# A change to a kernel

A Trainium2 kernel in raw Bass. Each change is traced through the code before it is run; then its result is given, and at the end why.

## The inputs

From the reference program:

~~~python
kernel_name = 'mk_flamingo_gated_d1_seqx_r8_024e00'
~~~

The reference program's inputs, by name, type and shape:

~~~text
x: float32 [32, 56, 128]
ctx_1024: float32 [32, 1500, 128]
g_xattn: float32 [1]
g_ffn: float32 [1]
L0_xattn_Wq: float32 [128, 1024]
L0_xattn_Wk: float32 [128, 1024]
L0_xattn_Wv: float32 [128, 1024]
L0_xattn_Wo: float32 [1024, 128]
L0_ffn_gamma1: float32 [128]
L0_ffn_Wq: float32 [128, 128]
L0_ffn_bq: float32 [128]
L0_ffn_Wdown: float32 [128, 64]
L0_ffn_bdown: float32 [64]
L0_ffn_Wup: float32 [64, 256]
L0_ffn_bup: float32 [256]
L0_ffn_Wo: float32 [128, 128]
L0_ffn_bo: float32 [128]
L0_ffn_gamma2: float32 [128]
L0_ffn_Wg: float32 [128, 8]
L0_ffn_bg: float32 [8]
L0_ffn_We: float32 [8, 128, 128]
~~~

## The kernel

This version passes the check below. Parts that the changes do not touch are left out, as marked.

~~~python
from contextlib import ExitStack
import numpy as np
import concourse.bass as bass
from concourse import mybir
ALU = mybir.AluOpType
ACT = mybir.ActivationFunctionType
AX = mybir.AxisListType
F32 = mybir.dt.float32
BF16 = mybir.dt.bfloat16
S = 56
D = 128
NP = 16
G = 64
TG = G + S
T = 2 * S
GT = 2 * T
DK = 64
C = 8
NT = 14
FH = 16
FD = 8
E = 8
L = 64
HP = 10
HQ = 6
NC = 2
XB = 4
WARM_UP = 7
HIDE = -1e30
LN_EPS = 1e-5
RMS_EPS = 1e-6
H_EPS = LN_EPS * RMS_EPS / (1 + RMS_EPS)
H_SCALE = (128 / (1 + RMS_EPS)) ** 0.5
X2_SCALE = 128 ** 0.5
COL_G1, COL_G2, COL_GATES, COL_WQ, COL_WO, COL_WG, COL_BQ, COL_BO, COL_BG, COLS = 0, 1, 2, 4, 132, 260, 268, 396, 524, 532
def first_step(f):
    return (128 * (f + 1) + T - 1) // T
TILE_AT = {first_step(f): f for f in range(NT)}
LAST_STEP = first_step(NT - 1) + 2
PROJECT_AT = {t: [("qk"[t % 2], t // 2 + 1, n) for n in range(4)] for t in range(2, NP - 2)}
def bank_uses():
    uses, count, ys = {}, [0, 0], [0]
    def fill(name, b):
        count[b] += 1
        uses[name] = (b, count[b], ys[0] if b == 0 else 0)
    def fills(kind, g, which):
        for k in which:
            fill((kind, g, k), 1 - k % 2)
    def new_y(p):
        uses["y", p] = tuple(count)
        ys[0] += 1
# ... lines 52 to 68 left out
USES = bank_uses()
def build(nc, xp, x_t, ctx_t, wq, wk, wv, wo, fw, fup, fdn, fwe, out):
    with ExitStack() as stack:
        def sb(name, shape, dt=F32):
            return stack.enter_context(nc.sbuf_tensor(name, shape, dt))
        def two(name, shape, dt=F32):
            return [sb(f"{name}_{i}", shape, dt) for i in range(2)]
        def sem(name):
            return stack.enter_context(nc.semaphore(name))
        ps_a = stack.enter_context(nc.psum_tensor("ps_a", [128, 2, 512], F32))
        ps_b = stack.enter_context(nc.psum_tensor("ps_b", [128, 2, 512], F32))
        ps_c = stack.enter_context(nc.psum_tensor("ps_c", [128, 2, 512], F32))
        ps_e = stack.enter_context(nc.psum_tensor("ps_e", [128, 2, 512], F32))
        ident = sb("ident", [128, 128])
# ... lines 83 to 99 left out
        fwe_sb = sb("fwe_sb", [128, E, D])
# ... lines 101 to 105 left out
        gates = sb("gates", [128, 3])
# ... lines 107 to 121 left out
        exb = [sb(f"exb_{i}", [128, E + 2, D]) for i in range(XB)]
# ... lines 123 to 130 left out
        prod1 = sb("prod1", [128, FH, FH, FD])
        prod2 = sb("prod2", [128, FH, FD, FH])
# ... lines 133 to 138 left out
        x2 = two("x2", [128, D + 1])
        ssq = two("ssq", [128, 1])
        r2 = two("r2", [128, 1])
        x2T = two("x2T", [128, 128])
        glog = two("glog", [128, E])
        gmax = two("gmax", [128, 1])
        gexp = two("gexp", [128, E])
        gsum = two("gsum", [128, 1])
        ginv = two("ginv", [128, 1])
        gate = two("gate", [128, E])
        out_sb = two("out_sb", [128, D])
        loads = """wk0_in wk1_in wq0_in wq1_in cT0_in cT_in xT0_in xT_in xp0_in xp_in wv_in wo_in fw_in fup_in fdn_in fwe_in""".split()
        names = """consts mask_ready pads_zeroed
            wq_centred wqc_copied_act wqc_copied_dve up_made bias_copied w1_ready wx_made wx_ready wo_scaled
            bdb_ready experts_scaled g2_scaled gates_ready
            a0_full a1_full a0_free a1_free
            moments1 var1 rstd1_ready
            scores_made nmax_ready shifted probs_exp psum_ready prinv_ready norm_dve norm_pool
            p_lo p_hi pT_lo pT_hi y_made x1T_ready
            f1_made x1_copied nmean_ready dvar_ready centred var2 rstd2_ready qkv_ready kv_copied prod1_pool prod1_ready logit_ready
            lmax_ready lshift_ready e_ready esum_ready prod2_ready prod2_pool einv_ready oraw_ready onorm_ready
            o_turned oT_ready o_made x2_ready ssq_ready r2_ready x2_turned x2T_ready
            glog_made glog_ready gmax_ready gexp_ready ginv_ready gate_ready lo_made hi_made lo_ready hi_ready
            sum5 sum2 sum1 out_ready stored0 stored1""".split()
        s = {n: sem(n) for n in loads + names}
        a_full = (s["a0_full"], s["a1_full"])
        stored = (s["stored0"], s["stored1"])
        a_free = (s["a0_free"], s["a1_free"])
        def score_banks(p):
            return ps_c if p == 1 else ps_b
        block = stack.enter_context(nc.Block())
        @block.sync
        def _(sp):
            sp.dma_start(wk_sb[:, 0:4, :], wk[:, 0:512].rearrange("d (c f) -> d c f", c=4)).then_inc(s["wk0_in"], 16)
            sp.dma_start(cT[:, 0:GT + G - S], ctx_t[:, 0:GT + G - S]).then_inc(s["cT0_in"], 16)
            sp.dma_start(wq_sb[:, 0:4, :], wq[:, 0:512].rearrange("d (c f) -> d c f", c=4)).then_inc(s["wq0_in"], 16)
            sp.dma_start(xp_sb[:, 0:2, :], xp[:, 0:2, :]).then_inc(s["xp0_in"], 16)
            sp.dma_start(wv_sb[:, :, :], wv.rearrange("d (r n) -> d r n", r=2)).then_inc(s["wv_in"], 16)
            sp.dma_start(xT[:, GT:], x_t[:, GT:]).then_inc(s["xT_in"], 16)
            sp.dma_start(cT[:, GT + G - S:], ctx_t[:, GT + G - S:]).then_inc(s["cT_in"], 16)
            sp.dma_start(wo_sb[:, :, :], wo.rearrange("(c p) f -> p c f", c=C)).then_inc(s["wo_in"], 16)
            sp.dma_start(fw_sb[:, :], fw).then_inc(s["fw_in"], 16)
            sp.dma_start(fup_sb[0:L + 1, :], fup).then_inc(s["fup_in"], 16)
            sp.dma_start(fdn_sb[0:L, :], fdn).then_inc(s["fdn_in"], 16)
            sp.dma_start(xp_sb[:, 2:NP, :], xp[:, 2:NP, :]).then_inc(s["xp_in"], 16)
            sp.dma_start(fwe_sb[:, :, :], fwe.rearrange("e d f -> d e f")).then_inc(s["fwe_in"], 16)
            for f in range(NT):
                sp.wait_ge(s["out_ready"], f + 1)
                sp.dma_start(out[f * 128:(f + 1) * 128, :], out_sb[f % 2][:, :]).then_inc(stored[f % 2], 16)
            for b in range(2):
                sp.wait_ge(stored[b], 8 * NT)
        @block.gpsimd
        def _(pool):
            nc.gpsimd.memset(minus_half[:, :], -0.5)
            nc.gpsimd.memset(ident[:, :], 0.0).then_inc(s["consts"], 1)
            pool.wait_ge(s["consts"], 1)
            nc.gpsimd.affine_select(out=ident[:, :], in_=ident[:, :], compare_op=ALU.not_equal, fill=1.0,
                                    base=0, pattern=[[-1, 128]], channel_multiplier=1).then_inc(s["consts"], 1)
            nc.gpsimd.memset(hide[:, :], 0.0).then_inc(s["consts"], 1)
            pool.wait_ge(s["consts"], 3)
            nc.gpsimd.tensor_scalar(cmat[:, :], ident[:, :], 1.0 / D, 1.0, ALU.subtract, ALU.mult).then_inc(s["consts"], 1)
            for b in range(2):
                h = hide[b * G:(b + 1) * G, :]
# ... lines 202 to 208 left out
            def row_scales(lo, hi, n):
                pool.wait_ge(s["moments1"], hi)
                nc.gpsimd.tensor_scalar(ve1[:, lo:hi], mv1[:, lo:hi, 1], LN_EPS, float(DK), ALU.add, ALU.mult).then_inc(s["var1"], 1)
                pool.wait_ge(s["var1"], n)
                nc.gpsimd.tensor_tensor(rstd1[:, lo:hi], ve1[:, lo:hi], minus_half[:, lo:hi], ALU.pow).then_inc(s["rstd1_ready"], 1)
            def norm(p):
                pool.wait_ge(s["prinv_ready"], p + 1)
                pr = probs[p % 2]
                nc.gpsimd.tensor_tensor(pr[0:TG, NC:C, :, 0:S], pr[0:TG, NC:C, :, 0:S],
                                        prinv[p % 2][0:TG, NC:C, :].unsqueeze(3).to_broadcast([TG, C - NC, 2, S]),
                                        ALU.mult).then_inc(s["norm_pool"], 1)
            def products(f):
                pool.wait_ge(s["qkv_ready"], f + 1)
                if f > 0:
                    pool.wait_ge(s["logit_ready"], f)
                t = fqkv[f % 2]
                nc.gpsimd.tensor_tensor(
                    prod1[:, 0:HP, :, :],
                    t[:, D:2 * D].rearrange("p (g d) -> p g d", g=FH).unsqueeze(1).to_broadcast([128, HP, FH, FD]),
                    t[:, 0:HP * FD].rearrange("p (h d) -> p h d", h=HP).unsqueeze(2).to_broadcast([128, HP, FH, FD]),
                    ALU.mult).then_inc(s["prod1_pool"], 1)
            def weighted(f):
                pool.wait_ge(s["e_ready"], f + 1)
                if f > 0:
                    pool.wait_ge(s["oraw_ready"], f)
                nc.gpsimd.tensor_tensor(
                    prod2[:, 0:HQ, :, :],
                    e_sb[f % 2][:, 0:HQ, :].unsqueeze(2).to_broadcast([128, HQ, FD, FH]),
                    fqkv[f % 2][:, 2 * D:3 * D].rearrange("p (d g) -> p d g", d=FD).unsqueeze(1).to_broadcast([128, HQ, FD, FH]),
                    ALU.mult).then_inc(s["prod2_pool"], 1)
            def outputs(f):
# ... lines 240 to 250 left out
                nc.gpsimd.tensor_tensor(out_sb[f % 2][:, :], x[:, 0, :], x[:, 4, :], ALU.add).then_inc(s["out_ready"], 1)
            def first_scale(f):
                pool.wait_ge(s["dvar_ready"], f + 1)
                nc.gpsimd.tensor_tensor(ve2[f % 2][:, :], eps2[:, :], dvar[f % 2][:, :].to_broadcast([128, 2]), ALU.add).then_inc(s["var2"], 1)
                pool.wait_ge(s["var2"], f + 1)
                nc.gpsimd.tensor_tensor(rstd2[f % XB][:, :], ve2[f % 2][:, :], minus_half[:, 0:2], ALU.pow).then_inc(s["rstd2_ready"], 1)
            def second_scale(f):
                pool.wait_ge(s["ssq_ready"], f + 1)
                nc.gpsimd.tensor_tensor(r2[f % 2][:, :], ssq[f % 2][:, :], minus_half[:, 0:1], ALU.pow).then_inc(s["r2_ready"], 1)
            def gating(f):
                pool.wait_ge(s["ginv_ready"], f + 1)
                pool.wait_ge(s["r2_ready"], f + 1)
                nc.gpsimd.tensor_scalar(gate[f % 2][:, :], gexp[f % 2][:, :], ginv[f % 2][:, :], r2[f % 2][:, :],
                                        ALU.mult, ALU.mult).then_inc(s["gate_ready"], 1)
            row_scales(0, 2, 1)
            norm(0)
            norm(1)
            row_scales(2, NP, 2)
            for t in range(2, LAST_STEP + 2):
                fa, fb, fc, fd = (TILE_AT.get(t - k) for k in range(4))
                if fb is not None:
                    products(fb)
                if fd is not None:
                    outputs(fd)
                if fc is not None:
                    second_scale(fc)
                if t < NP:
                    norm(t)
                if fa is not None:
                    first_scale(fa)
                if fb is not None:
                    weighted(fb)
                if fc is not None:
                    gating(fc)
        @block.scalar
        def _(act):
            act.dma_start(wk_sb[:, 4:8, :], wk[:, 512:1024].rearrange("d (c f) -> d c f", c=4)).then_inc(s["wk1_in"], 16)
            act.dma_start(xT[:, 0:GT], x_t[:, 0:GT]).then_inc(s["xT0_in"], 16)
            act.dma_start(wq_sb[:, 4:8, :], wq[:, 512:1024].rearrange("d (c f) -> d c f", c=4)).then_inc(s["wq1_in"], 16)
            act.wait_ge(s["consts"], 1)
            nc.scalar.activation(junk[:, 0:1], minus_half[:, 0:1], ACT.Exp)
            def project(kind, g, k):
                b, n, _ = USES[kind, g, k]
                dst = qT[g % 2] if kind == "q" else kT
                act.wait_ge(a_full[b], n)
                if kind == "k" and k == 0 and g:
                    act.wait_ge(s["scores_made"], 2 * g)
                nc.scalar.copy(dst[:, 2 * k:2 * k + 2, :],
                               ps_a[:, b, 0:2 * GT].rearrange("p (c t) -> p c t", c=2)).then_inc(a_free[b], 1)
            def values(p, bt):
                b, n, _ = USES["v", p, bt]
                act.wait_ge(a_full[b], n)
                nc.scalar.copy(v_sb[p % 2][:, bt, :, :], ps_a[:, b, :].rearrange("p (c d) -> p c d", c=C)).then_inc(a_free[b], 1)
            def attended(p, half):
                b, n, _ = USES["o", p, half]
                act.wait_ge(a_full[b], n)
                nc.scalar.copy(aT[p % 2][:, 4 * half:4 * half + 4, :],
                               ps_a[:, b, 0:4 * T].rearrange("p (c t) -> p c t", c=4)).then_inc(a_free[b], 1)
            def exps(p):
                act.wait_ge(s["shifted"], p + 1)
                act.wait_ge(s["rstd1_ready"], 1 if p < 2 else 2)
                nc.scalar.activation(probs[p % 2][0:TG, :, :, 0:S].rearrange("p c r k -> p r c k"),
                                     score_banks(p)[0:TG, :, 0:C * S].rearrange("p r (c k) -> p r c k", c=C), ACT.Exp,
                                     scale=rstd1[0:TG, p:p + 1]).then_inc(s["probs_exp"], 1)
# ... lines 315 to 330 left out
            def kv_copy(f):
                act.wait_ge(s["qkv_ready"], f + 1)
                nc.scalar.copy(ps_e[:, f % 2, 2 * D:4 * D], fqkv[f % 2][:, D:3 * D]).then_inc(s["kv_copied"], 1)
            def head_exps(f):
                act.wait_ge(s["lshift_ready"], f + 1)
                nc.scalar.activation(e_sb[f % 2][:, :, :].rearrange("p h g -> p (h g)"), ps_e[:, f % 2, 0:2 * D], ACT.Exp,
                                     scale=float(FD) ** -0.5).then_inc(s["e_ready"], 1)
            def o_copy(f):
                act.wait_ge(s["o_turned"], f + 1)
                nc.scalar.copy(oT[f % 2][:, :], ps_c[:, 0, 0:128]).then_inc(s["oT_ready"], 1)
            def squares(f):
                if f == 0:
                    act.wait_ge(s["g2_scaled"], 1)
                act.wait_ge(s["x2_ready"], f + 1)
                nc.scalar.activation(junk[:, :], x2[f % 2][:, :], ACT.Square, accum_out=ssq[f % 2][:, :]).then_inc(s["ssq_ready"], 1)
                nc.scalar.activation(exb[f % XB][:, E, :], x2[f % 2][:, 0:D], ACT.Copy, scale=gates[:, 2:3])
            def x2_copy(f):
                act.wait_ge(s["x2_turned"], f + 1)
                nc.scalar.copy(x2T[f % 2][:, :], ps_c[:, 0, 128:256]).then_inc(s["x2T_ready"], 1)
            def gate_exps(f):
                act.wait_ge(s["gmax_ready"], f + 1)
                nc.scalar.activation(gexp[f % 2][:, :], glog[f % 2][:, :], ACT.Exp, bias=gmax[f % 2][:, :],
                                     accum_out=gsum[f % 2][:, :]).then_inc(s["gexp_ready"], 1)
            def experts(f, half):
                act.wait_ge(s["gate_ready"], f + 1)
                act.wait_ge(s["hi_made" if half else "lo_made"], f + 1)
                for e in range(4 * half, 4 * half + 4):
                    last = nc.scalar.activation(exb[f % XB][:, e, :], ps_c[:, half, e % 4 * D:(e % 4 + 1) * D],
                                                ACT.Copy, scale=gate[f % 2][:, e:e + 1])
                last.then_inc(s["hi_ready" if half else "lo_ready"], 1)
            for k in range(4):
                project("k", 0, k)
            act.wait_ge(s["wq_centred"], 1)
            nc.scalar.copy(wqc[:, 0:4, :], ps_e[:, 0, :].rearrange("p (c f) -> p c f", c=4)).then_inc(s["wqc_copied_act"], 1)
            for k in range(4):
                project("q", 0, k)
# ... lines 367 to 370 left out
            act.wait_ge(s["fw_in"], 16)
            nc.scalar.activation(gates[:, 0:2], fw_sb[:, COL_GATES:COL_GATES + 2], ACT.Tanh).then_inc(s["gates_ready"], 1)
            for k in range(4):
                project("q", 1, k)
# ... lines 375 to 378 left out
                project("k", 1, k)
            turned_probs(1)
            attended(0, 0)
            attended(0, 1)
            attended(1, 0)
            attended(1, 1)
            for t in range(2, LAST_STEP + 1):
                fa, fb, fc = (TILE_AT.get(t - k) for k in range(3))
                if fc is not None:
                    o_copy(fc)
                if t < NP:
                    exps(t)
                if fc is not None:
# ... lines 392 to 409 left out
                    attended(t, 1)
                if fc is not None:
                    experts(fc, 0)
                if fa is not None:
                    kv_copy(fa)
                if fc is not None:
                    experts(fc, 1)
        @block.vector
        def _(dve):
            for i in range(2):
                nc.vector.memset(probs[i][:, :, :, S:G], 0.0).then_inc(s["pads_zeroed"], 1)
                nc.vector.memset(x2[i][:, D:D + 1], RMS_EPS ** 0.5).then_inc(s["pads_zeroed"], 1)
                nc.vector.memset(eps2[:, i:i + 1], (D * LN_EPS, D * H_EPS)[i]).then_inc(s["pads_zeroed"], 1)
            dve.wait_ge(s["pads_zeroed"], 6)
            def rows(lo, hi):
                for p in range(lo, hi):
                    ins = nc.vector.bn_stats(st1[:, p, :], xp_sb[:, p, :])
                return ins
            def score_max(p):
                dve.wait_ge(s["scores_made"], p + 1)
                nc.vector.tensor_reduce(nmax[p % 2][0:TG, :, :], score_banks(p)[0:TG, :, 0:C * S].rearrange("p r (c k) -> p r c k", c=C),
                                        AX.X, ALU.max, negate=True).then_inc(s["nmax_ready"], 1)
            def prob_sums(p):
                dve.wait_ge(s["probs_exp"], p + 1)
                nc.vector.tensor_reduce(psums[p % 2][0:TG, :, :], probs[p % 2][0:TG, :, :, 0:S], AX.X, ALU.add).then_inc(s["psum_ready"], 1)
            def norm(p):
                dve.wait_ge(s["psum_ready"], p + 1)
                nc.vector.reciprocal(prinv[p % 2][0:TG, :, :], psums[p % 2][0:TG, :, :]).then_inc(s["prinv_ready"], 1)
                dve.wait_ge(s["prinv_ready"], p + 1)
                pr = probs[p % 2]
                nc.vector.tensor_tensor(pr[0:TG, 0:NC, :, 0:S], pr[0:TG, 0:NC, :, 0:S],
                                        prinv[p % 2][0:TG, 0:NC, :].unsqueeze(3).to_broadcast([TG, NC, 2, S]),
                                        ALU.mult).then_inc(s["norm_dve"], 1)
            def new_x1(p):
                dve.wait_ge(s["y_made"], p + 1)
                nc.vector.scalar_tensor_tensor(out=x1T[:, p * T:(p + 1) * T], in0=ps_a[:, 0, 0:T], scalar=gates[:, 0:1],
                                               in1=xT[:, p * T:(p + 1) * T], op0=ALU.mult, op1=ALU.add).then_inc(s["x1T_ready"], 1)
            def scaled_qkv(f):
                dve.wait_ge(s["rstd2_ready"], f + 1)
                nc.vector.scalar_tensor_tensor(out=fqkv[f % 2][:, :], in0=ps_e[:, f % 2, D:4 * D], scalar=rstd2[f % XB][:, 1:2],
                                               in1=bias[:, :], op0=ALU.mult, op1=ALU.add).then_inc(s["qkv_ready"], 1)
            def products(f):
                dve.wait_ge(s["kv_copied"], f + 1)
                nc.vector.tensor_tensor(
                    prod1[:, HP:FH, :, :],
                    ps_e[:, f % 2, 2 * D:3 * D].rearrange("p (g d) -> p g d", g=FH).unsqueeze(1).to_broadcast([128, FH - HP, FH, FD]),
                    fqkv[f % 2][:, HP * FD:D].rearrange("p (h d) -> p h d", h=FH - HP).unsqueeze(2).to_broadcast([128, FH - HP, FH, FD]),
                    ALU.mult).then_inc(s["prod1_ready"], 1)
            def logits(f):
                dve.wait_ge(s["prod1_ready"], f + 1)
                dve.wait_ge(s["prod1_pool"], f + 1)
                nc.vector.tensor_reduce(ps_e[:, f % 2, 0:2 * D].rearrange("p (h g) -> p h g", h=FH), prod1[:, :, :, :],
                                        AX.X, ALU.add).then_inc(s["logit_ready"], 1)
            def shifted_logits(f):
                lg = ps_e[:, f % 2, 0:2 * D].rearrange("p (h g) -> p h g", h=FH)
                dve.wait_ge(s["logit_ready"], f + 1)
                nc.vector.tensor_reduce(lmax[f % 2][:, :], lg, AX.X, ALU.max).then_inc(s["lmax_ready"], 1)
                dve.wait_ge(s["lmax_ready"], f + 1)
                nc.vector.tensor_tensor(lg, lg, lmax[f % 2][:, :].unsqueeze(2).to_broadcast([128, FH, FH]),
                                        ALU.subtract).then_inc(s["lshift_ready"], 1)
            def weighted(f):
                dve.wait_ge(s["e_ready"], f + 1)
                nc.vector.tensor_reduce(esum[f % 2][:, :], e_sb[f % 2][:, :, :], AX.X, ALU.add).then_inc(s["esum_ready"], 1)
                nc.vector.tensor_tensor(
                    prod2[:, HQ:FH, :, :],
                    e_sb[f % 2][:, HQ:FH, :].unsqueeze(2).to_broadcast([128, FH - HQ, FD, FH]),
                    ps_e[:, f % 2, 3 * D:4 * D].rearrange("p (d g) -> p d g", d=FD).unsqueeze(1).to_broadcast([128, FH - HQ, FD, FH]),
                    ALU.mult).then_inc(s["prod2_ready"], 1)
            def mixed_heads(f):
                dve.wait_ge(s["esum_ready"], f + 1)
                nc.vector.reciprocal(einv[f % 2][:, :], esum[f % 2][:, :]).then_inc(s["einv_ready"], 1)
                dve.wait_ge(s["prod2_ready"], f + 1)
                dve.wait_ge(s["prod2_pool"], f + 1)
                nc.vector.tensor_reduce(ps_e[:, f % 2, 0:D].rearrange("p (h d) -> p h d", h=FH), prod2[:, :, :, :],
                                        AX.X, ALU.add).then_inc(s["oraw_ready"], 1)
            def normed_heads(f):
                dve.wait_ge(s["oraw_ready"], f + 1)
                dve.wait_ge(s["einv_ready"], f + 1)
                nc.vector.tensor_tensor(onorm[f % 2][:, :].rearrange("p (h d) -> p h d", h=FH), ps_e[:, f % 2, 0:D].rearrange("p (h d) -> p h d", h=FH),
                                        einv[f % 2][:, :].unsqueeze(2).to_broadcast([128, FH, FD]), ALU.mult).then_inc(s["onorm_ready"], 1)
            def new_x2(f):
                dve.wait_ge(s["o_made"], f + 1)
                nc.vector.scalar_tensor_tensor(out=x2[f % 2][:, 0:D], in0=xc[f % XB][:, :], scalar=rstd2[f % XB][:, 0:1], in1=ps_c[:, 1, 0:D],
                                               op0=ALU.mult, op1=ALU.add).then_inc(s["x2_ready"], 1)
            def gate_logits(f):
                dve.wait_ge(s["glog_made"], f + 1)
                dve.wait_ge(s["r2_ready"], f + 1)
                nc.vector.scalar_tensor_tensor(out=glog[f % 2][:, :], in0=ps_c[:, 1, 256:256 + E], scalar=r2[f % 2][:, :],
                                               in1=fw_sb[:, COL_BG:COL_BG + E], op0=ALU.mult, op1=ALU.add).then_inc(s["glog_ready"], 1)
                dve.wait_ge(s["glog_ready"], f + 1)
                nc.vector.tensor_reduce(gmax[f % 2][:, :], glog[f % 2][:, :], AX.X, ALU.max, negate=True).then_inc(s["gmax_ready"], 1)
            def gate_sum(f):
                dve.wait_ge(s["gexp_ready"], f + 1)
                nc.vector.reciprocal(ginv[f % 2][:, :], gsum[f % 2][:, :]).then_inc(s["ginv_ready"], 1)
            dve.wait_ge(s["xp0_in"], 16)
            rows(0, 2).then_inc(s["moments1"], 1)
            dve.wait_ge(s["moments1"], 1)
            for p in range(2):
                ins = nc.vector.bn_aggr(mv1[:, p, :], st1[:, p, :])
            ins.then_inc(s["moments1"], 1)
            dve.wait_ge(s["wq_centred"], 2)
            nc.vector.tensor_copy(wqc[:, 4:8, :], ps_e[:, 1, :].rearrange("p (c f) -> p c f", c=4)).then_inc(s["wqc_copied_dve"], 1)
            score_max(0)
            score_max(1)
# ... lines 514 to 531 left out
            dve.wait_ge(s["wx_made"], 1)
            nc.vector.tensor_copy(wx[:, :], ps_e[:, 0, 0:3 * D]).then_inc(s["wx_ready"], 1)
            dve.wait_ge(s["moments1"], 3)
            for p in range(2, NP):
                ins = nc.vector.bn_aggr(mv1[:, p, :], st1[:, p, :])
            ins.then_inc(s["moments1"], 13)
            dve.wait_ge(s["gates_ready"], 1)
            new_x1(0)
            nc.vector.tensor_scalar(gates[:, 2:3], gates[:, 1:2], D ** 0.5, None, ALU.mult).then_inc(s["g2_scaled"], 1)
            nc.vector.tensor_scalar(g2_sb[:, :], fw_sb[:, COL_G2:COL_G2 + 1], X2_SCALE, None, ALU.mult).then_inc(s["g2_scaled"], 1)
            dve.wait_ge(s["g2_scaled"], 2)
            dve.wait_ge(s["gates_ready"], 1)
            dve.wait_ge(s["fwe_in"], 16)
            nc.vector.tensor_scalar(fwe_sb[:, :, :], fwe_sb[:, :, :], g2_sb[:, 0:1], gates[:, 1:2], ALU.mult, ALU.mult).then_inc(s["experts_scaled"], 1)
            for t in range(2, LAST_STEP + 1):
                fa, fb, fc = (TILE_AT.get(t - k) for k in range(3))
                if t < NP:
                    score_max(t)
                if fb is not None:
                    products(fb)
                if t <= NP:
# ... lines 553 to 564 left out
                    weighted(fb)
                if fc is not None:
                    gate_sum(fc)
                if fa is not None:
                    scaled_qkv(fa)
                if fb is not None:
                    mixed_heads(fb)
                    normed_heads(fb)
        @block.tensor
        def _(pe):
            pe.wait_ge(s["consts"], 2)
            for _n in range(WARM_UP):
                nc.tensor.matmul(ps_b[:, 0, 0:128], ident[:, :], ident[:, :], start=True, stop=True)
            def mm(o, lhsT, rhs, start=True, stop=True):
                return nc.tensor.matmul(o, lhsT, rhs, start=start, stop=stop, skip_group_check=True)
            def free_bank(b, n, ys):
                if n > 1:
                    pe.wait_ge(a_free[b], n - 1)
                if ys:
                    pe.wait_ge(s["x1T_ready"], ys)
            def project(kind, g, k):
                w, src = (wqc, xT) if kind == "q" else (wk_sb, cT)
                b, n, ys = USES[kind, g, k]
                free_bank(b, n, ys)
                for j in range(2):
                    ins = mm(ps_a[:, b, j * GT:(j + 1) * GT], w[:, 2 * k + j, :], src[:, g * GT:(g + 1) * GT])
                ins.then_inc(a_full[b], 1)
            def values(p, bt):
                b, n, ys = USES["v", p, bt]
                free_bank(b, n, ys)
                t0 = (2 * p + bt) * S
                for r in range(2):
                    ins = mm(ps_a[r * G:(r + 1) * G, b, :], cT[:, t0:t0 + G], wv_sb[:, r, :])
                ins.then_inc(a_full[b], 1)
            def scores(p):
                banks, q, k, t0 = score_banks(p), qT[p // 2 % 2], kT, p % 2 * T
                if p >= 2:
                    last = p if p > 2 else 1
                    pe.wait_ge(s["pT_lo"], last)
                    pe.wait_ge(s["pT_hi"], last)
                for bt, r in ((0, 0), (1, 1), (1, 0), (0, 1)):
                    rows = slice(r * G, r * G + S)
                    mm(banks[bt * G:(bt + 1) * G, r, 0:C * S], ident_b[rows, r * G:(r + 1) * G],
                       hide_b[rows, :, :].rearrange("p c k -> p (c k)"), stop=False)
                for ch in range(C):
                    for bt, r in ((0, 0), (1, 1), (1, 0), (0, 1)):
                        t = slice(t0 + bt * S, t0 + (bt + 1) * S)
                        ins = mm(banks[bt * G:bt * G + S, r, ch * S:(ch + 1) * S], q[r * G:(r + 1) * G, ch, t],
                                 k[r * G:(r + 1) * G, ch, t], start=False, stop=False)
                ins.then_inc(s["scores_made"], 1)
            def shift(p):
                pe.wait_ge(s["nmax_ready"], p + 1)
                for r in range(2):
                    ins = mm(score_banks(p)[0:TG, r, 0:C * S], ident_b[0:TG, 0:TG],
                             nmax[p % 2][0:TG, r, :].unsqueeze(2).to_broadcast([TG, C, S]), start=False)
                ins.then_inc(s["shifted"], 1)
# ... lines 621 to 628 left out
            def attend(p):
                pe.wait_ge(s["pT_lo"], p + 1)
                pe.wait_ge(s["pT_hi"], p + 1)
                for half in range(2):
                    b, n, ys = USES["o", p, half]
                    free_bank(b, n, ys)
                probs_t, v = probsT[p % 2], v_sb[p % 2]
                for ch in range(4):
                    for bt in range(2):
                        for half, r in ((0, 0), (0, 1), (1, 1), (1, 0)):
                            c, j = 4 * half + ch, half ^ r
                            ins = mm(ps_a[j * G:(j + 1) * G, USES["o", p, half][0], ch * T + bt * S:ch * T + (bt + 1) * S],
                                     v[r * G:r * G + S, bt, c, :], probs_t[r * G:r * G + S, c, bt * S:(bt + 1) * S])
                            if ch == 3 and bt == 1 and r == (0 if half else 1):
                                ins.then_inc(a_full[USES["o", p, half][0]], 1)
            def new_y(p):
                for b in range(2):
                    pe.wait_ge(a_free[b], USES["y", p][b])
                if p:
                    pe.wait_ge(s["x1T_ready"], p)
                for ch in range(C):
                    ins = mm(ps_a[:, 0, 0:T], wo_sb[:, ch, :], aT[p % 2][:, ch, :], start=(ch == 0), stop=(ch == C - 1))
                ins.then_inc(s["y_made"], 1)
            def first(f):
                pe.wait_ge(s["x1T_ready"], first_step(f))
                if f >= 2:
                    pe.wait_ge(s["onorm_ready"], f - 1)
                x = x1T[:, f * 128:(f + 1) * 128]
                nc.tensor.transpose(ps_e[:, f % 2, 0:D], x, ident[:, :])
                mm(ps_e[:, f % 2, D:4 * D], x, wx[:, :]).then_inc(s["f1_made"], 1)
            def turn_o(f):
                pe.wait_ge(s["onorm_ready"], f + 1)
                if f > 0:
                    pe.wait_ge(s["lo_ready"], f)
                nc.tensor.transpose(ps_c[:, 0, 0:128], onorm[f % 2][:, :], ident[:, :]).then_inc(s["o_turned"], 1)
            def new_o(f):
                if f > 0:
                    pe.wait_ge(s["hi_ready"], f)
                else:
                    pe.wait_ge(s["wo_scaled"], 2)
                mm(ps_c[:, 1, 0:D], ident[:, :], fw_sb[:, COL_BO:COL_BO + D], stop=False)
                pe.wait_ge(s["oT_ready"], f + 1)
                mm(ps_c[:, 1, 0:D], oT[f % 2][:, :], fw_sb[:, COL_WO:COL_WO + D], start=False).then_inc(s["o_made"], 1)
            def turn_x2(f):
                pe.wait_ge(s["x2_ready"], f + 1)
                nc.tensor.transpose(ps_c[:, 0, 128:256], x2[f % 2][:, 0:D], ident[:, :]).then_inc(s["x2_turned"], 1)
            def gate_logits(f):
                pe.wait_ge(s["x2T_ready"], f + 1)
                mm(ps_c[:, 1, 256:256 + E], x2T[f % 2][:, :], fwg_sb[:, :]).then_inc(s["glog_made"], 1)
            def expert_half(f, n):
                pe.wait_ge(s["glog_ready"], f + 1)
                mm(ps_c[:, n, :], x2T[f % 2][:, :], fwe_sb[:, n * 4:(n + 1) * 4, :].rearrange("p e f -> p (e f)")).then_inc(s["hi_made" if n else "lo_made"], 1)
            pe.wait_ge(s["cT0_in"], 16)
            for k in range(4):
                if k % 2 == 0:
                    pe.wait_ge(s["wk1_in" if k else "wk0_in"], 16)
                project("k", 0, k)
            pe.wait_ge(s["consts"], 4)
            for n in range(2):
                pe.wait_ge(s["wq1_in" if n else "wq0_in"], 16)
                mm(ps_e[:, n, :], cmat[:, :], wq_sb[:, 4 * n:4 * n + 4, :].rearrange("p c f -> p (c f)")).then_inc(s["wq_centred"], 1)
            pe.wait_ge(s["xT0_in"], 16)
            for k in range(4):
                if k % 2 == 0:
                    pe.wait_ge(s["wqc_copied_dve" if k else "wqc_copied_act"], 1)
                project("q", 0, k)
            pe.wait_ge(s["mask_ready"], 1)
# ... lines 696 to 713 left out
            pe.wait_ge(s["wqc_copied_dve"], 1)
            mm(ps_e[:, 0, 0:2 * D], fdn_sb[0:L, :], fup_sb[0:L, 0:2 * D]).then_inc(s["up_made"], 1)
            pe.wait_ge(s["bdb_ready"], 1)
            mm(ps_e[:, 1, 0:2 * D], bdb[0:L + 1, :], fup_sb[0:L + 1, 0:2 * D]).then_inc(s["up_made"], 1)
            for k in range(4):
                project("k", 1, k)
            turn_probs(1)
            attend(0)
            pe.wait_ge(s["w1_ready"], 1)
            mm(ps_e[:, 0, 0:3 * D], cmat[:, :], w1[:, :]).then_inc(s["wx_made"], 1)
            pe.wait_ge(s["wo_in"], 16)
            new_y(0)
            attend(1)
            for t in range(2, LAST_STEP + 1):
                fa, fc = TILE_AT.get(t), TILE_AT.get(t - 2)
                if t < NP:
                    scores(t)
                if t <= NP:
                    new_y(t - 1)
                if fc is not None:
                    turn_o(fc)
                if t < NP:
                    shift(t)
                if fc is not None:
                    new_o(fc)
                for fill in PROJECT_AT.get(t, ()):
                    project(*fill)
                if fa is not None:
                    if fa == 0:
                        pe.wait_ge(s["wx_ready"], 1)
                        pe.wait_ge(s["bias_copied"], 1)
# ... lines 745 to 756 left out
                        pe.wait_ge(s["experts_scaled"], 1)
                    expert_half(fc, 0)
                if t < NP:
                    attend(t)
                if fc is not None:
                    expert_half(fc, 1)
def kernel(**inputs):
    import concourse.bacc as bacc
    from concourse.bass_utils import run_bass_kernel_spmd
    def rows(a, n):
        return np.ascontiguousarray(np.broadcast_to(np.asarray(a).reshape(1, -1), (n, np.asarray(a).size)))
    i = {k: np.asarray(v) for k, v in inputs.items()}
    x = i["x"]
# ... lines 770 to 790 left out
    for name, a in laid.items():
        a = np.ascontiguousarray(a)
        arrays[f"in_{name}"] = a
        args.append(nc.dram_tensor(f"in_{name}", a.shape, mybir.dt.from_np(a.dtype), kind="ExternalInput").ap())
    out = nc.dram_tensor("out", (NP * T, D), F32, kind="ExternalOutput").ap()
# ... lines 796 to 799 left out
~~~

## The check

Each version is built for the chip and then run in the instruction-level simulator with its race detector on. The run must end, and the outputs must be finite and agree with the reference within bounds. A version can fail by a data race, a semaphore race, a deadlock, NaN or inf, wrong values, a read of memory that it has not written, or a refusal by the build. The simulator fills memory that was never written with NaN and refuses most reads of bytes that still belong to an earlier tile.

## Change 1, to the kernel above

~~~diff
--- before.py
+++ after.py
@@ -37,6 +37,11 @@
     return (128 * (f + 1) + T - 1) // T
 TILE_AT = {first_step(f): f for f in range(NT)}
 LAST_STEP = first_step(NT - 1) + 2
+TAIL = 14
+PE_LOGITS = (10, 11, 12)
+PE_MIXED = (12,)
+BIG = {11: "b", 12: "a", 13: "b"}
+STAY_WARM = 12
 PROJECT_AT = {t: [("qk"[t % 2], t // 2 + 1, n) for n in range(4)] for t in range(2, NP - 2)}
 def bank_uses():
     uses, count, ys = {}, [0, 0], [0]
@@ -157,7 +162,7 @@
             p_lo p_hi pT_lo pT_hi y_made x1T_ready
             f1_made x1_copied nmean_ready dvar_ready centred var2 rstd2_ready qkv_ready kv_copied prod1_pool prod1_ready logit_ready
             lmax_ready lshift_ready e_ready esum_ready prod2_ready prod2_pool einv_ready oraw_ready onorm_ready
-            o_turned oT_ready o_made x2_ready ssq_ready r2_ready x2_turned x2T_ready
+            o_turned oT_ready o_made x2_ready x2_scaled last_base last_acc last_half last_sum last_out ssq_ready r2_ready x2_turned x2T_ready
             glog_made glog_ready gmax_ready gexp_ready ginv_ready gate_ready lo_made hi_made lo_ready hi_ready
             sum5 sum2 sum1 out_ready stored0 stored1""".split()
         s = {n: sem(n) for n in loads + names}
@@ -166,6 +171,8 @@
         a_free = (s["a0_free"], s["a1_free"])
         def score_banks(p):
             return ps_c if p == 1 else ps_b
+        def expert_banks(f):
+            return {"a": ps_a, "b": ps_b}[BIG[f]] if f in BIG else ps_c
         block = stack.enter_context(nc.Block())
         @block.sync
         def _(sp):
@@ -183,7 +190,10 @@
             sp.dma_start(xp_sb[:, 2:NP, :], xp[:, 2:NP, :]).then_inc(s["xp_in"], 16)
             sp.dma_start(fwe_sb[:, :, :], fwe.rearrange("e d f -> d e f")).then_inc(s["fwe_in"], 16)
             for f in range(NT):
-                sp.wait_ge(s["out_ready"], f + 1)
+                if f == NT - 1:
+                    sp.wait_ge(s["last_out"], 1)
+                else:
+                    sp.wait_ge(s["out_ready"], f + 1)
                 sp.dma_start(out[f * 128:(f + 1) * 128, :], out_sb[f % 2][:, :]).then_inc(stored[f % 2], 16)
             for b in range(2):
                 sp.wait_ge(stored[b], 8 * NT)
@@ -262,11 +272,15 @@
                 pool.wait_ge(s["r2_ready"], f + 1)
                 nc.gpsimd.tensor_scalar(gate[f % 2][:, :], gexp[f % 2][:, :], ginv[f % 2][:, :], r2[f % 2][:, :],
                                         ALU.mult, ALU.mult).then_inc(s["gate_ready"], 1)
+            def last_residual(f):
+                x = exb[f % XB]
+                pool.wait_ge(s["x2_scaled"], f + 1)
+                nc.gpsimd.tensor_tensor(x[:, E, :], x[:, E, :], x[:, E + 1, :], ALU.add).then_inc(s["last_base"], 1)
             row_scales(0, 2, 1)
             norm(0)
             norm(1)
             row_scales(2, NP, 2)
-            for t in range(2, LAST_STEP + 2):
+            for t in range(2, TAIL):
                 fa, fb, fc, fd = (TILE_AT.get(t - k) for k in range(4))
                 if fb is not None:
                     products(fb)
@@ -281,6 +295,24 @@
                 if fb is not None:
                     weighted(fb)
                 if fc is not None:
+                    gating(fc)
+            for t in range(TAIL, LAST_STEP + 1):
+                fa, fb, fc, fd = (TILE_AT.get(t - k) for k in range(4))
+                if fb is not None:
+                    products(fb)
+                if t < NP:
+                    norm(t)
+                if fc is not None:
+                    second_scale(fc)
+                if fa is not None:
+                    first_scale(fa)
+                if fc == NT - 1:
+                    last_residual(fc)
+                if fd is not None:
+                    outputs(fd)
+                if fb is not None:
+                    weighted(fb)
+                if fc is not None and fc < NT - 1:
                     gating(fc)
         @block.scalar
         def _(act):
@@ -343,7 +375,7 @@
                     act.wait_ge(s["g2_scaled"], 1)
                 act.wait_ge(s["x2_ready"], f + 1)
                 nc.scalar.activation(junk[:, :], x2[f % 2][:, :], ACT.Square, accum_out=ssq[f % 2][:, :]).then_inc(s["ssq_ready"], 1)
-                nc.scalar.activation(exb[f % XB][:, E, :], x2[f % 2][:, 0:D], ACT.Copy, scale=gates[:, 2:3])
+                nc.scalar.activation(exb[f % XB][:, E, :], x2[f % 2][:, 0:D], ACT.Copy, scale=gates[:, 2:3]).then_inc(s["x2_scaled"], 1)
             def x2_copy(f):
                 act.wait_ge(s["x2_turned"], f + 1)
                 nc.scalar.copy(x2T[f % 2][:, :], ps_c[:, 0, 128:256]).then_inc(s["x2T_ready"], 1)
@@ -355,7 +387,7 @@
                 act.wait_ge(s["gate_ready"], f + 1)
                 act.wait_ge(s["hi_made" if half else "lo_made"], f + 1)
                 for e in range(4 * half, 4 * half + 4):
-                    last = nc.scalar.activation(exb[f % XB][:, e, :], ps_c[:, half, e % 4 * D:(e % 4 + 1) * D],
+                    last = nc.scalar.activation(exb[f % XB][:, e, :], expert_banks(f)[:, half, e % 4 * D:(e % 4 + 1) * D],
                                                 ACT.Copy, scale=gate[f % 2][:, e:e + 1])
                 last.then_inc(s["hi_ready" if half else "lo_ready"], 1)
             for k in range(4):
@@ -382,7 +414,7 @@
             attended(0, 1)
             attended(1, 0)
             attended(1, 1)
-            for t in range(2, LAST_STEP + 1):
+            for t in range(2, TAIL):
                 fa, fb, fc = (TILE_AT.get(t - k) for k in range(3))
                 if fc is not None:
                     o_copy(fc)
@@ -413,6 +445,38 @@
                 if fa is not None:
                     kv_copy(fa)
                 if fc is not None:
+                    experts(fc, 1)
+            for t in range(TAIL, LAST_STEP + 1):
+                fa, fb, fc = (TILE_AT.get(t - k) for k in range(3))
+                if fc is not None:
+                    o_copy(fc)
+                if t < NP:
+                    exps(t)
+                if fc is not None:
+                    squares(fc)
+                for fill in PROJECT_AT.get(t, ()):
+                    project(*fill)
+                if fa is not None:
+                    x1_copy(fa)
+                if fc is not None:
+                    x2_copy(fc)
+                if t < NP:
+                    values(t, 0)
+                if fb is not None:
+                    head_exps(fb)
+                if t < NP:
+                    values(t, 1)
+                    turned_probs(t)
+                if fc is not None:
+                    gate_exps(fc)
+                if t < NP:
+                    attended(t, 0)
+                    attended(t, 1)
+                if fc is not None:
+                    experts(fc, 0)
+                if fa is not None:
+                    kv_copy(fa)
+                if fc is not None and fc < NT - 1:
                     experts(fc, 1)
         @block.vector
         def _(dve):
@@ -450,6 +514,8 @@
                                                in1=bias[:, :], op0=ALU.mult, op1=ALU.add).then_inc(s["qkv_ready"], 1)
             def products(f):
                 dve.wait_ge(s["kv_copied"], f + 1)
+                if f - 1 in PE_LOGITS:
+                    dve.wait_ge(s["logit_ready"], f)
                 nc.vector.tensor_tensor(
                     prod1[:, HP:FH, :, :],
                     ps_e[:, f % 2, 2 * D:3 * D].rearrange("p (g d) -> p g d", g=FH).unsqueeze(1).to_broadcast([128, FH - HP, FH, FD]),
@@ -470,14 +536,17 @@
             def weighted(f):
                 dve.wait_ge(s["e_ready"], f + 1)
                 nc.vector.tensor_reduce(esum[f % 2][:, :], e_sb[f % 2][:, :, :], AX.X, ALU.add).then_inc(s["esum_ready"], 1)
+                if f - 1 in PE_MIXED:
+                    dve.wait_ge(s["oraw_ready"], f)
                 nc.vector.tensor_tensor(
                     prod2[:, HQ:FH, :, :],
                     e_sb[f % 2][:, HQ:FH, :].unsqueeze(2).to_broadcast([128, FH - HQ, FD, FH]),
                     ps_e[:, f % 2, 3 * D:4 * D].rearrange("p (d g) -> p d g", d=FD).unsqueeze(1).to_broadcast([128, FH - HQ, FD, FH]),
                     ALU.mult).then_inc(s["prod2_ready"], 1)
-            def mixed_heads(f):
+            def head_scales(f):
                 dve.wait_ge(s["esum_ready"], f + 1)
                 nc.vector.reciprocal(einv[f % 2][:, :], esum[f % 2][:, :]).then_inc(s["einv_ready"], 1)
+            def head_sums(f):
                 dve.wait_ge(s["prod2_ready"], f + 1)
                 dve.wait_ge(s["prod2_pool"], f + 1)
                 nc.vector.tensor_reduce(ps_e[:, f % 2, 0:D].rearrange("p (h d) -> p h d", h=FH), prod2[:, :, :, :],
@@ -501,6 +570,31 @@
             def gate_sum(f):
                 dve.wait_ge(s["gexp_ready"], f + 1)
                 nc.vector.reciprocal(ginv[f % 2][:, :], gsum[f % 2][:, :]).then_inc(s["ginv_ready"], 1)
+            def last_gating(f):
+                dve.wait_ge(s["ginv_ready"], f + 1)
+                dve.wait_ge(s["r2_ready"], f + 1)
+                nc.vector.tensor_scalar(gate[f % 2][:, :], gexp[f % 2][:, :], ginv[f % 2][:, :], r2[f % 2][:, :],
+                                        ALU.mult, ALU.mult).then_inc(s["gate_ready"], 1)
+            def last_experts(f):
+                x = exb[f % XB]
+                dve.wait_ge(s["last_base"], 1)
+                dve.wait_ge(s["gate_ready"], f + 1)
+                dve.wait_ge(s["hi_made"], f + 1)
+                for e in range(4, E):
+                    if e > 4:
+                        dve.wait_ge(s["last_acc"], e - 4)
+                    nc.vector.scalar_tensor_tensor(out=x[:, E, :], in0=expert_banks(f)[:, 1, (e - 4) * D:(e - 3) * D], scalar=gate[f % 2][:, e:e + 1],
+                                                   in1=x[:, E, :], op0=ALU.mult, op1=ALU.add).then_inc(s["last_acc"], 1)
+            def last_sums(f):
+                x = exb[f % XB]
+                dve.wait_ge(s["lo_ready"], f + 1)
+                nc.vector.tensor_tensor(x[:, 0:2, :], x[:, 0:2, :], x[:, 2:4, :], ALU.add).then_inc(s["last_half"], 1)
+                dve.wait_ge(s["last_half"], 1)
+                nc.vector.tensor_tensor(x[:, 0, :], x[:, 0, :], x[:, 1, :], ALU.add).then_inc(s["last_sum"], 1)
+                dve.wait_ge(s["last_acc"], 4)
+                dve.wait_ge(s["last_sum"], 1)
+                dve.wait_ge(stored[f % 2], 16 * (f // 2))
+                nc.vector.tensor_tensor(out_sb[f % 2][:, :], x[:, 0, :], x[:, E, :], ALU.add).then_inc(s["last_out"], 1)
             dve.wait_ge(s["xp0_in"], 16)
             rows(0, 2).then_inc(s["moments1"], 1)
             dve.wait_ge(s["moments1"], 1)
@@ -543,7 +637,7 @@
             dve.wait_ge(s["gates_ready"], 1)
             dve.wait_ge(s["fwe_in"], 16)
             nc.vector.tensor_scalar(fwe_sb[:, :, :], fwe_sb[:, :, :], g2_sb[:, 0:1], gates[:, 1:2], ALU.mult, ALU.mult).then_inc(s["experts_scaled"], 1)
-            for t in range(2, LAST_STEP + 1):
+            for t in range(2, TAIL):
                 fa, fb, fc = (TILE_AT.get(t - k) for k in range(3))
                 if t < NP:
                     score_max(t)
@@ -568,8 +662,44 @@
                 if fa is not None:
                     scaled_qkv(fa)
                 if fb is not None:
-                    mixed_heads(fb)
+                    head_scales(fb)
+                    head_sums(fb)
                     normed_heads(fb)
+            for t in range(TAIL, LAST_STEP + 1):
+                fa, fb, fc = (TILE_AT.get(t - k) for k in range(3))
+                if t < NP:
+                    score_max(t)
+                if fb is not None:
+                    products(fb)
+                if t <= NP:
+                    new_x1(t - 1)
+                if fc is not None:
+                    new_x2(fc)
+                if t < NP:
+                    prob_sums(t)
+                    norm(t)
+                if fa is not None:
+                    scaled_qkv(fa)
+                if fb is not None and fb not in PE_LOGITS:
+                    logits(fb)
+                if fb is not None:
+                    shifted_logits(fb)
+                if fc is not None:
+                    gate_logits(fc)
+                if fb is not None:
+                    weighted(fb)
+                if fc is not None:
+                    gate_sum(fc)
+                if fb is not None:
+                    head_scales(fb)
+                if fb is not None and fb not in PE_MIXED:
+                    head_sums(fb)
+                if fb is not None:
+                    normed_heads(fb)
+                if fc == NT - 1:
+                    last_gating(fc)
+                    last_experts(fc)
+                    last_sums(fc)
         @block.tensor
         def _(pe):
             pe.wait_ge(s["consts"], 2)
@@ -658,15 +788,20 @@
                 mm(ps_e[:, f % 2, D:4 * D], x, wx[:, :]).then_inc(s["f1_made"], 1)
             def turn_o(f):
                 pe.wait_ge(s["onorm_ready"], f + 1)
-                if f > 0:
+                if f > 0 and f - 1 in BIG:
+                    pe.wait_ge(s["x2T_ready"], f)
+                elif f > 0:
                     pe.wait_ge(s["lo_ready"], f)
                 nc.tensor.transpose(ps_c[:, 0, 0:128], onorm[f % 2][:, :], ident[:, :]).then_inc(s["o_turned"], 1)
-            def new_o(f):
-                if f > 0:
+            def bias_o(f):
+                if f > 0 and f - 1 in BIG:
+                    pe.wait_ge(s["glog_ready"], f)
+                elif f > 0:
                     pe.wait_ge(s["hi_ready"], f)
                 else:
                     pe.wait_ge(s["wo_scaled"], 2)
                 mm(ps_c[:, 1, 0:D], ident[:, :], fw_sb[:, COL_BO:COL_BO + D], stop=False)
+            def new_o(f):
                 pe.wait_ge(s["oT_ready"], f + 1)
                 mm(ps_c[:, 1, 0:D], oT[f % 2][:, :], fw_sb[:, COL_WO:COL_WO + D], start=False).then_inc(s["o_made"], 1)
             def turn_x2(f):
@@ -676,8 +811,39 @@
                 pe.wait_ge(s["x2T_ready"], f + 1)
                 mm(ps_c[:, 1, 256:256 + E], x2T[f % 2][:, :], fwg_sb[:, :]).then_inc(s["glog_made"], 1)
             def expert_half(f, n):
-                pe.wait_ge(s["glog_ready"], f + 1)
-                mm(ps_c[:, n, :], x2T[f % 2][:, :], fwe_sb[:, n * 4:(n + 1) * 4, :].rearrange("p e f -> p (e f)")).then_inc(s["hi_made" if n else "lo_made"], 1)
+                if f not in BIG:
+                    pe.wait_ge(s["glog_ready"], f + 1)
+                elif BIG[f] == "a":
+                    pe.wait_ge(s["x2T_ready"], f + 1)
+                    pe.wait_ge(s["x1T_ready"], NP)
+                    pe.wait_ge(a_free[n], USES["y", NP - 1][n])
+                else:
+                    pe.wait_ge(s["x2T_ready"], f + 1)
+                    pe.wait_ge(s["pT_lo"], NP)
+                    pe.wait_ge(s["pT_hi"], NP)
+                    if f - 2 in BIG:
+                        pe.wait_ge(s["lo_ready"], f - 1)
+                        pe.wait_ge(s["hi_ready"], f - 1)
+                mm(expert_banks(f)[:, n, :], x2T[f % 2][:, :], fwe_sb[:, n * 4:(n + 1) * 4, :].rearrange("p e f -> p (e f)")).then_inc(s["hi_made" if n else "lo_made"], 1)
+            def logit_sums(f):
+                pe.wait_ge(s["prod1_ready"], f + 1)
+                pe.wait_ge(s["prod1_pool"], f + 1)
+                for d in range(FD):
+                    ins = mm(ps_e[:, f % 2, 0:2 * D], ident[:, :], prod1[:, :, :, d].rearrange("p h g -> p (h g)"),
+                             start=(d == 0), stop=(d == FD - 1))
+                ins.then_inc(s["logit_ready"], 1)
+            def head_sums(f):
+                pe.wait_ge(s["prod2_ready"], f + 1)
+                pe.wait_ge(s["prod2_pool"], f + 1)
+                for g in range(FH):
+                    ins = mm(ps_e[:, f % 2, 0:D], ident[:, :], prod2[:, :, :, g].rearrange("p h d -> p (h d)"),
+                             start=(g == 0), stop=(g == FH - 1))
+                ins.then_inc(s["oraw_ready"], 1)
+            def stay_warm():
+                pe.wait_ge(s["pT_hi"], NP)
+                pe.wait_ge(s["lo_ready"], 12)
+                for _n in range(STAY_WARM):
+                    nc.tensor.matmul(ps_b[:, 0, 0:128], ident[:, :], ident[:, :], start=True, stop=True)
             pe.wait_ge(s["cT0_in"], 16)
             for k in range(4):
                 if k % 2 == 0:
@@ -724,7 +890,7 @@
             pe.wait_ge(s["wo_in"], 16)
             new_y(0)
             attend(1)
-            for t in range(2, LAST_STEP + 1):
+            for t in range(2, TAIL):
                 fa, fc = TILE_AT.get(t), TILE_AT.get(t - 2)
                 if t < NP:
                     scores(t)
@@ -735,6 +901,7 @@
                 if t < NP:
                     shift(t)
                 if fc is not None:
+                    bias_o(fc)
                     new_o(fc)
                 for fill in PROJECT_AT.get(t, ()):
                     project(*fill)
@@ -760,6 +927,42 @@
                     attend(t)
                 if fc is not None:
                     expert_half(fc, 1)
+            for t in range(TAIL, LAST_STEP + 1):
+                fa, fb, fc = TILE_AT.get(t), TILE_AT.get(t - 1), TILE_AT.get(t - 2)
+                if t < NP:
+                    scores(t)
+                if t <= NP:
+                    new_y(t - 1)
+                if fc is not None:
+                    bias_o(fc)
+                    turn_o(fc)
+                if t < NP:
+                    shift(t)
+                if fc is not None:
+                    new_o(fc)
+                if fa is not None:
+                    first(fa)
+                if fc is not None:
+                    turn_x2(fc)
+                if fb in PE_LOGITS:
+                    logit_sums(fb)
+                if t < NP:
+                    values(t, 0)
+                    values(t, 1)
+                if fc is not None:
+                    gate_logits(fc)
+                if t < NP:
+                    turn_probs(t)
+                if fc is not None:
+                    expert_half(fc, 0)
+                if t < NP:
+                    attend(t)
+                if fc is not None:
+                    expert_half(fc, 1)
+                if fb in PE_MIXED:
+                    head_sums(fb)
+                if t == LAST_STEP - 1:
+                    stay_warm()
 def kernel(**inputs):
     import concourse.bacc as bacc
     from concourse.bass_utils import run_bass_kernel_spmd
~~~

### Trace

1. Hunks in order.
- Constants TAIL=14, PE_LOGITS, PE_MIXED, BIG, STAY_WARM.
- New semaphores x2_scaled, last_base, last_acc, last_half, last_sum, last_out.
- `expert_banks`: ps_a, ps_b or ps_c.
- SP: the store of tile 13 waits `last_out`.
- Pool: `last_residual`; main loop ends at TAIL; a tail loop to LAST_STEP; the old extra step LAST_STEP+1 goes.
- Act: `x2_scaled` increment; experts read `expert_banks`; tail loop skips experts(13,1).
- DVE: waits in products and weighted; mixed_heads split; last_gating, last_experts, last_sums; tail loop.
- PE: turn_o and bias_o waits; expert_half banks; logit_sums, head_sums, stay_warm; tail loop.

2. Schedule. T=112, first_step(f)=(128(f+1)+111)//112. f=0: 239//112=2; f=5: 879//112=7; f=6: 1007//112=8; f=7: 1135//112=10; f=10: 1519//112=13; f=11: 1647//112=14; f=12: 1775//112=15; f=13: 1903//112=16. LAST_STEP=18. No tile starts at 9. Tail steps 14..18: t=14: fa=11, fb=10, fc=9, fd=8. t=15: 12, 11, 10, 9. t=16: 13, 12, 11, 10. t=17: fb=13, fc=12, fd=11. t=18: fc=13, fd=12. So Pool outputs run through tile 12, and tile 13 goes through last_sums. The count of out_ready reaches 13, which SP needs for f=12 only. The dropped step 19 held outputs(13) alone.

3. PE_LOGITS is 10, 11, 12, met as fb at t=14, 15, 16. DVE skips logits there, PE runs logit_sums, and logit_ready rises once per tile from either engine. Could increments be confused between engines? Tile 9's logits is DVE at t=13; PE's tile 10 sums wait `prod1_ready >= 11`, which DVE posts after that reduce in its queue. DVE's reduce increment is awaited by shifted_logits(9) before products(10). Ordered. Tile 13 by DVE waits prod1_ready 14, after `logit_ready >= 13` in products(13). Ordered.

4. prod1 reuse. DVE products(11) waits `logit_ready >= 11`, i.e. tile 10's PE sums done. f-1 in PE_LOGITS covers f=11, 12, 13. Pool products waits logit_ready f for every f above 0. products(10) on DVE follows its own logits(9), awaited by shifted_logits(9).

5. Logit arithmetic. prod1 is [128,16,16,8]; `prod1[:, :, :, d].rearrange("p h g -> p (h g)")` has h step 128 and g step 8, so it merges to one dimension of 256, step 8. Out is ps_e[:, f%2, 0:256], fp32, one bank. ident stationary in f32. prod2 is [128, h, d, g]; index g gives h step 128, d step 16, mergeable into 128. Good. start clears the bits of the whole bank: other groups in that bank are finished, data stays.

6. ps_e bank hazards in logit_sums(10) at t=14, bank 0. Columns 256:512 hold k and v copies (kv_copy). DVE products(10) reads the k copy; logit_sums waits prod1_ready, which follows. Is Act's kv_copy(10) done? products waited kv_copied. Columns 0:128 hold the transposed x1 until x1_copy and centring: those happen in fa's step, and scaled_qkv(10) reads 128:512 before. The x1_copy lines are left out; rstd2_ready depends on dvar and so on them. The logits were written to the same columns by DVE before, with the same predecessors. Other accesses in the bank while PE runs: DVE after products(10) in t=14 does new_x1(13) (ps_a), new_x2(9) (ps_c), prob_sums, norm, then scaled_qkv(11) on bank 1, then shifted_logits(10), which waits logit_ready 11. Act: x1_copy(11) bank 1, head_exps(10) after lshift, kv_copy(11) bank 1. Clear.

7. head_sums on PE, fb=12 at t=16: bank 0, columns 0:128. It waits prod2_ready 13 and prod2_pool 13. DVE weighted(12) reads v from bank 0 before posting. Logit columns 0:256 were read by head_exps(12), which e_ready covers. DVE then gate_sum, head_scales, normed_heads waits oraw_ready 13. Tile 13's products etc. at t=17 use bank 1. prod2: DVE weighted(13) waits `oraw_ready >= 13`; Pool weighted waits it too. DVE weighted(12) rewriting prod2 after its own head_sums(11): normed_heads(11) waited oraw_ready 12. Fine.

8. Tile 13's `first(13)` at t=16 writes ps_e bank 1; it waits `onorm_ready >= 12`, tile 11's finish. That is at DVE t=15. Good; ps_e bank 1's e_sb reads of tile 11 are earlier.

9. PE order in t=14..16 for deadlock. t=14, PE: scores(14), new_y(13), bias_o(9), turn_o(9), shift(14), new_o(9), first(11), turn_x2(9), logit_sums(10), values(14). logit_sums waits DVE products(10), which waits kv_copied 11, Act's kv_copy(10) at t=13: done independent of t=14. DVE order: score_max(14) (needs scores), products(10), new_x1(13), new_x2(9), prob_sums(14). new_x2(9) needs o_made, PE earlier. first(11) waits x1T_ready 14, i.e. new_x1(13), before new_x2 in DVE. turn_x2 needs x2_ready, after. Pool products(10) is first in t=14 and waits qkv_ready 11 and logit_ready 10. Fine. bias_o before turn_o: bias_o(9) waits `hi_ready >= 9`, Act's experts(8,1) at t=13 or earlier. Tile 8 starts at 11, fc at 13: good.

10. DVE tail moves scaled_qkv(11) before shifted_logits(10). It needs rstd2_ready 12: Pool first_scale(11) needs dvar from Act x1_copy(11) after squares(9), PE first(11). Act order: o_copy(9), exps, squares(9), x1_copy(11), x2_copy(9), values, head_exps(10). Does Act's chain at x1_copy wait DVE? Its lines are left out; names nmean_ready, dvar_ready, centred belong to it; in the main order it stood before head_exps too. Pool t=14: products(10), norm(14) (prinv_ready 15, DVE norm before scaled_qkv), second_scale(9) (ssq_ready, Act squares), first_scale(11), outputs(8), weighted(10) (e_ready). outputs(8) needs lo/hi_ready 9, past. No loop appears. Pool main loop had outputs before norm; outputs(9) at t=15 needs experts(9,1) of Act t=14. Act experts(9,1) needs gate_ready 10, Pool gating(9) at the end of t=14, which needs ginv_ready from DVE gate_sum(9), after weighted(10). PE attend(14), expert_half(9,1) follow. Fine.

11. t=16: DVE products(12) waits logit_ready 12 (t=15). t=16 has `t <= NP`: new_x1(15), new_y(15). scaled_qkv(13), then shifted_logits(12) waits logit_sums(12), which sits on PE after turn_x2(11). Closed. x1T_ready for tile 13 is first_step 16 = NP. Good.

12. Big banks. Tile 11 ("b") at t=16: ps_b, waits pT_lo, pT_hi 16. ps_b holds scores of p=15 and, by unseen turn_probs, perhaps transposes. pT counts are per p with `last = p` for scores(p): same guard as scores(16) would have. Tile 12 ("a") at t=17: waits x1T_ready 16 (DVE read of y(15) done) and a_free per USES["y",15], whose Act reads are all fills before y; bank 0's reader of y is DVE. Tile 13 ("b"), t=18: f-2=11, waits lo_ready 12, hi_ready 12. Semaphores: hi_ready total 13, experts(13,1) skipped. Good.

13. stay_warm at t=17 end (LAST_STEP-1) writes ps_b bank 0 after lo_ready 12 (Act finished reading bank 0 of tile 11). Later expert_half(13,0) is on PE in order. Any reader of bank 0 then? Act experts(11,0) done. hi bank is 1. Nothing else on ps_b. expert_half(13,0) starts with start=True and overwrites.

14. ps_c for big tiles: turn_o(12) at t=17: f-1=11 in BIG, waits `x2T_ready >= 12`: x2_copy(11) read 128:256 done; o_copy(11) read earlier on Act, before. But is any other reader of ps_c bank 0 active? No experts there. turn_o(11): f-1=10 not BIG, waits lo_ready 11. Tile 10's hi: bias_o(11) waits hi_ready 11. bias_o(12) waits glog_ready 12: DVE gate_logits(11) read done, and new_x2(11) read earlier in the DVE queue. Bank 1: bias_o(13) likewise 13. gate_logits(12) writes bank 1 after x2T_ready 13; new_x2(12) read finished through x2_ready. Within a bank: turn_x2 writes bank 0 while Act o_copy? x2_ready follows o_made follows oT_ready. Good.

15. The moved bias_o opens an accumulation in bank 1, then turn_o writes bank 0, shift ps_b: no clear of bank 1 before new_o's second matmul. Good.

16. x2T reuse: expert_half(11) reads x2T[1]; x2_copy(13) at t=18 writes x2T[1] after x2_turned 14, PE in order after expert_half(11,1); matmuls complete in order. gate reuse: gate[1] for tile 13 is written by DVE last_gating at t=18, while Act experts(11) read gate[1] at t=16. Does DVE have that order? ginv_ready(13) needs gexp(13) on Act, queued after experts(11,1); gexp_ready's increment after earlier Act work in a strict FIFO. Pool's gating relied on the same chain. Pool's own gating(11) write precedes through gate_ready, Act. gate_ready 14: Pool gating(12) is 13, and experts(12,0) of Act waits it before gate_exps(13). Ordered.

17. last_residual(13), Pool t=18: x[:,E] written by squares with x2_scaled 14 and E+1 by the x1/centred residual (x1_copy left out). x2_scaled counts one per tile, 14. outputs' lines are left out, so whether slot E+1 is a summand there cannot be seen; `E + 2` slots make it 10 slots, with sum5, sum2, sum1, so slots 0..9 halve to 5, then 2, and `x[:, 0, :], x[:, 4, :]` last. Consistent. Who writes E+1, and is it ordered before Pool? x1_copy on Act at t=16 or Pool; squares is later on Act in FIFO, so x2_scaled covers an Act write.

18. last_experts: hi_made 14 is on ps_b bank 1, while Act reads bank 0: distinct. exb E accumulates with last_acc waits 1, 2, 3 for e=5, 6, 7. First trip waits last_base. gate cross-engine covered. scalar_tensor_tensor has one PSUM input. last_sums: lo_ready 14, x slots 0:2 and 2:4, half, then slot 0; last_acc 4. `stored[1] >= 16*6 = 96`: odd tiles 1, 3, 5, 7, 9, 11 = 6 stores. Pool's own out_sb write 11 precedes its store. SP's final wait 8*14=112=7*16. Good.

19. exb[13%4=1] was used by tile 9: Act squares(13) and Pool outputs(9) at t=15; the guard for reuse lies before x1_copy or in omitted lines. DVE reads nothing older. Act experts(13,0) writes slots 0:4 at t=18: outputs(9) ran at Pool t=15 before Pool's weighted(11)... second_scale at t=18, which gate_ready depends on. But x1_copy(13) writes slot E+1 at t=16, if on Act: tile 9's sum there is outputs(9), now placed after first_scale(12) in Pool t=15. Act x1_copy(13) at t=16 follows head_exps(11), t=15, which needs lshift(11), DVE scaled_qkv(12), and of Pool's queue only up to first_scale(12). Is outputs(9) before it by something? Act kv_copy(12) needs qkv_ready 13, same. Act experts(10,0) at t=15 waits gate_ready 11, Pool gating(10) after outputs(9). That closes: its first sum finished? gating's completion against outputs' final wait-chained sums: outputs waits its sums, so the reading sum is complete.

20. Riskiest: ps_b reuse by tile 11, closed by `pe.wait_ge(s["pT_lo"], NP)` and pT_hi, and gate_ready's switch to DVE, closed by Act's wait. DVE's prob_sums/score_max for p=15 read ps_b earlier, before shift. Act's exps(15) read before turn. No printed line breaks an order; the forecast is a pass, with the omitted x1_copy and outputs bodies as residual doubt.

Verdict before the run: it passes the check (chance of passing: 80 in 100).

### Result

The version passed the check.

## Why change 1 passed

A near version failed with a semaphore race:

~~~text
SemaphoreRace: DVE (I-1992) increments semaphore 200:out_ready from 13 to 14 and is not ordered after SP (I-90)'s wait for it >= 13, which can be met by Pool (I-492) (incremented it to 13) and also by this update: on hardware the wait may pass after either.
~~~

From that version to this one:

~~~diff
--- before.py
+++ after.py
@@ -163,5 +163,5 @@
             f1_made x1_copied nmean_ready dvar_ready centred var2 rstd2_ready qkv_ready kv_copied prod1_pool prod1_ready logit_ready
             lmax_ready lshift_ready e_ready esum_ready prod2_ready prod2_pool einv_ready oraw_ready onorm_ready
-            o_turned oT_ready o_made x2_ready x2_scaled last_base last_acc last_half last_sum ssq_ready r2_ready x2_turned x2T_ready
+            o_turned oT_ready o_made x2_ready x2_scaled last_base last_acc last_half last_sum last_out ssq_ready r2_ready x2_turned x2T_ready
             glog_made glog_ready gmax_ready gexp_ready ginv_ready gate_ready lo_made hi_made lo_ready hi_ready
             sum5 sum2 sum1 out_ready stored0 stored1""".split()
@@ -191,5 +191,8 @@
             sp.dma_start(fwe_sb[:, :, :], fwe.rearrange("e d f -> d e f")).then_inc(s["fwe_in"], 16)
             for f in range(NT):
-                sp.wait_ge(s["out_ready"], f + 1)
+                if f == NT - 1:
+                    sp.wait_ge(s["last_out"], 1)
+                else:
+                    sp.wait_ge(s["out_ready"], f + 1)
                 sp.dma_start(out[f * 128:(f + 1) * 128, :], out_sb[f % 2][:, :]).then_inc(stored[f % 2], 16)
             for b in range(2):
@@ -592,5 +595,5 @@
                 dve.wait_ge(s["last_sum"], 1)
                 dve.wait_ge(stored[f % 2], 16 * (f // 2))
-                nc.vector.tensor_tensor(out_sb[f % 2][:, :], x[:, 0, :], x[:, E, :], ALU.add).then_inc(s["out_ready"], 1)
+                nc.vector.tensor_tensor(out_sb[f % 2][:, :], x[:, 0, :], x[:, E, :], ALU.add).then_inc(s["last_out"], 1)
             dve.wait_ge(s["xp0_in"], 16)
             rows(0, 2).then_inc(s["moments1"], 1)
~~~

The change moves the last tile's final add from Pool to DVE: `last_sums` writes `out_sb[f % 2]` for tile 13, while Pool's `outputs` still makes tiles 0 to 12. Two engines now produce what SP stores, so the easiest place to break was the semaphore SP waits on.

In the near version DVE's add incremented `out_ready` from 13 to 14. SP waits `out_ready` for 13 before storing tile 12, and Pool's increment makes that 13. Nothing orders DVE's add after SP's wait, nor after Pool's last add: its waits are `last_acc`, `last_sum` and `stored[f % 2]` with `16 * (f // 2)`, which is 96, six stores of odd tiles, the latest being tile 11. Tile 12 goes to `stored[0]`. So the wait for 13 could be met by either engine's increment, as the message says, and SP might store tile 12 before Pool had written it.

The passing version gives DVE its own semaphore: `.then_inc(s["last_out"], 1)`, and SP takes `sp.wait_ge(s["last_out"], 1)` when `f == NT - 1`. Now `out_ready` has one producer and stops at 13. The rule, that a wait must not be met by different unordered increments, comes from the message and the check.

The trace in hindsight. The forecast was right. Step 2 decided it, though thinly: "The count of out_ready reaches 13, which SP needs for f=12 only." It noted that tile 13 goes through `last_sums`, but never asked what a DVE increment of `out_ready` would have met. Step 3 asked that question for `logit_ready`, step 16 for `gate_ready`; both orders hold.

Step 20 is false where it says that DVE's `prob_sums` for p=15 read ps_b before shift: `prob_sums` reads `probs[p % 2]` in SBUF, after `probs_exp`, which follows the shift; only `score_max` reads ps_b there, and that read does come before the shift. Step 17's count of 14 for `x2_scaled` holds. Step 12's "hi_ready total 13" holds too.

Steps 6, 10, 12, 17 and 19 leaned on the left-out `x1_copy`, `outputs`, `turn_probs` or `bank_uses`. The pass settles those doubts for the simulator only; a chip run is not run.

To carry over. When a change hands the last item of a counted stream to a second engine, check whether its increment could meet a wait meant for the first engine's earlier item, and whether it has a semaphore of its own.
